# A change to a kernel

A Trainium2 kernel in raw Bass. Each change is traced through the code before it is run; then its result is given, and at the end why.

## The inputs

From the reference program:

~~~python
kernel_name = 'mk_flamingo_gated_d1_seqx_r8_ee8ec2'
~~~

The reference program's inputs, by name, type and shape:

~~~text
x: float32 [32, 128, 128]
ctx_1024: float32 [32, 128, 128]
g_xattn: float32 [1]
g_ffn: float32 [1]
L0_xattn_Wqkv: float32 [128, 384]
L0_xattn_bqkv: float32 [384]
L0_xattn_Wqkv_aux: float32 [128, 384]
L0_xattn_bqkv_aux: float32 [384]
L0_xattn_Wo: float32 [128, 128]
L0_xattn_bo: float32 [128]
L0_xattn_g: float32 [16]
L0_ffn_gate_w: float32 [64, 128]
L0_ffn_gate_bias: float32 [64]
L0_ffn_We_gate: float32 [64, 128, 64]
L0_ffn_We_up: float32 [64, 128, 64]
L0_ffn_We_down: float32 [64, 64, 128]
L0_ffn_Ws_gate: float32 [128, 64]
L0_ffn_Ws_up: float32 [128, 64]
L0_ffn_Ws_down: float32 [64, 128]
~~~

## The kernel

This version passes the check below. Parts that the changes do not touch are left out, as marked.

~~~python
from contextlib import ExitStack
import concourse.bass as bass
from concourse import mybir
F32 = mybir.dt.float32
F32R = mybir.dt.float32r
BF16 = mybir.dt.bfloat16
FP16 = mybir.dt.float16
ALU = mybir.AluOpType
ACT = mybir.ActivationFunctionType
AXX = mybir.AxisListType.X
P = 128
H, DH = 16, 8
PART = 3
Q_AT = (1, 2, 0)
K_AT = (0, 1, 2)
ROWS_S = 6 * DH
SHIFT = 60
# ... lines 18 to 28 stand in the diff
ROUNDS = UNITS // 2
E, F = 64, 64
NG, TG, TK = 8, 4, 8
ROUTE_SCALE = 2.5
LOW, MARK, LOWER, HIGH = -3.0e38, -3.2e38, -3.4e38, 3.0e38
class Map:
    def __init__(self, nc, base, end):
        self.nc, self.at, self.end = nc, base, end
    def __call__(self, name, shape, dt):
        size = {F32: 4, F32R: 4, BF16: 2, FP16: 2}[dt]
        for n in shape[1:]:
            size *= n
        t = self.nc.alloc_sbuf_tensor_at(name, shape, dt, offset=self.at)
        self.at += (size + 31) // 32 * 32
        assert self.at <= self.end, (name, self.at, self.end)
        return t
def wait(eng, sem, value):
    if isinstance(value, int) and value <= 0:
        return
    eng.wait_ge(sem, value)
def wait_tick(nc, sem, value, tick):
    wait(nc.vector, sem, value)
    if not isinstance(value, int):
        nc.vector.tensor_copy(tick[0:1, 1:2], tick[0:1, 0:1])
def build(nc, x, ctx, g_xattn, g_ffn, Wqkv, bqkv, Wqkv_aux, bqkv_aux, Wo, bo, g_head,
          gate_w, gate_bias, We_gate, We_up, We_down, Ws_gate, Ws_up, Ws_down, out):
    NB = x.shape[0]
    CH = 2
    TC = CH * P
    base = (nc.sbuf_base + 63) // 64 * 64
    end = nc.sbuf_usable_end
# ... lines 60 to 65 left out
    with ExitStack() as ctx_:
# ... lines 67 to 102 left out
        cw_base = keep.at
# ... lines 104 to 127 left out
def attention(nc, sem, m, m_cw, psum, v):
# ... lines 129 to 136 left out
    NB, CH, TC = v["NB"], v["CH"], v["TC"]
    gw_in, gbias, xld, g_in, xl_in = v["gw_in"], v["gbias"], v["xld"], v["g_in"], v["xl_in"]
    NC = NB // CH
    BODY = 2 * CH
    LOOPS = NB // BODY
    NST = 3
    NX = 6
    HALF = P // 2
    HH = H // 2
    x2 = [m(f"x2_{i}", [P, CH, P], F32) for i in range(2)]
    late = NC - 3
    stack_q, stack_k = [], []
    for i in range(NST):
        base = m.at
        stack_q.append(m(f"stack_q{i}", [P, HH, CH, P], BF16))
        stack_k.append(m(f"stack_k{i}", [P, HH, CH, 2, P], BF16))
        if i == late % NST:
            m_late = Map(nc, base, m.at)
        if i == (late + 1) % NST:
            hhi_at = base
        if i == (late + 2) % NST:
            hlo_at = base
    kones = m("kones", [P, 4], BF16)
    x_at = m.at
    xin = [m(f"xin{i}", [P, CH, P], F32) for i in range(NX)]
    cin_at = m.at
# ... lines 163 to 171 left out
    xcT_at = m.at
    xcT = [m(f"xcT{i}", [P, 2, TC], F32) for i in range(2)]
# ... lines 174 to 177 left out
    rest = m("rest", [P, TC], F32)
    mid_at = m.at
    V = [m(f"V{i}", [P, 2, CH, H, VW], F32) for i in range(2)]
    prob = [m(f"prob{i}", [P, 2, HPU * P], F32) for i in range(RP)]
    mx = [m(f"mx{i}", [P, 4, HH], F32) for i in range(2)]
    nmax = m("nmax", [P, 8, 2, HH], BF16)
# ... lines 184 to 224 left out
    s_bank, st_bank, o_bank, misc = psum[0:2], psum[2:4], psum[4:6], psum[6:8]
    GR = K * NG
    f_sig_p = s_bank[0][:, 0:K * E]
    f_sc_p = s_bank[0][:, K * E:K * E + 4 * GR].rearrange("p (g e) -> p g e", e=4)
    def spare(first, n):
        return s_bank[1][:, first * GR:(first + n) * GR].rearrange("p (g e) -> p g e", e=n)
    f_top_p, f_low_p, f_mid_b = spare(0, 2), spare(2, 2), spare(4, 2)
    f_tb_p, f_lb_p, f_top_c, f_mid_c, f_pen_p = (spare(6 + n, 1) for n in range(5))
    f_wsum_p = s_bank[1][:, 11 * GR:11 * GR + K]
# ... lines 234 to 247 left out
    qk_ev, ka_ev, v_ev = sem("qk_copied"), sem("ka_copied"), sem("v_ready")
# ... lines 249 to 252 left out
    stk0 = [[sem(f"first_stack_half{a}_loaded{c}") for c in range(CH)] for a in range(2)]
    stk = [[sem(f"stack_half{a}_loaded{i}") for i in range(NST)] for a in range(2)]
    s_mm, mx_ok = sem("scores_for_max"), sem("max_taken")
    nm_neg, nm_hi, nm_ok, nm_mm, nm_ev = (sem(n) for n in (
        "max_negated", "nmax_hi", "nmax_ready", "nmax_transposed", "nmaxT_ready"))
    neg = misc[1][:, P:P + 4 * HH].rearrange("p (e h) -> p e h", h=HH)
    shift, shift_zero = sem("shift_rows_loaded"), sem("shift_rows_cleared")
    stack_clear = sem("stacks_cleared")
    st_mm, p_ok, pv_ok = sem("shifted_scores"), sem("p_ready"), sem("pv_done")
    o_ev, ot_mm, rd_ok, at_ok = sem("o_copied"), sem("o_transposed"), sem("rden_ready"), sem("att_ready")
    at_mm, at_ev, wo_mm = sem("att_transposed"), sem("attT_ready"), sem("wo_done")
    xb_ok, x2_ok = sem("xres_biased"), sem("x2_ready")
    x2_st = v["x2_st"]
    cv_hi, cv_lo = sem("weights_hi_ready"), sem("weights_lo_ready")
    fc_ok, fg_mm, fg_ev = sem("first_consts"), sem("gate_w_transposed"), sem("gate_wT_ready")
    fst_ok, fmv_ok, fvar_ok, frs_ok, fxn_ok = (sem(f"first_{n}") for n in ("stats", "mv", "var", "rstd", "xn"))
    fxt_mm, fhi_ok, fxT_ok, flo_ok = (sem(f"first_{n}") for n in ("x2_transposed", "xhi", "xT", "xlo"))
    flg_mm, fe_ok, fs_ok, frt, frd_ok, frw_ok, fwt_mm = (sem(f"first_{n}") for n in (
        "logits", "exponentials", "sigmoids", "route_step", "route_denominators", "route_weights", "weights_turned"))
    warm_ok = sem("silu_table_warm")
    fwt_ev, fwt_st = sem("first_wT_ready"), sem("first_wT_stored")
    x_v = x.rearrange("(n k) t d -> n t k d", k=CH)
    c_v = ctx.rearrange("(n k) t d -> n t k d", k=CH)
    x2_v = x2d.rearrange("(n k) t d -> n t k d", k=CH)
    q_v = q_d.rearrange("n s (d h) c t -> n (s d) (h c t)", d=DH)
    q0_v = q0_d.rearrange("c s (d h) t -> c (s d) (h t)", d=DH)
    k0_v = k0_d.rearrange("c s (d h) a t -> c (s d) (h a t)", d=DH)
    k_v = k_d.rearrange("n s (d h) c a t -> n (s d) (h c a t)", d=DH)
    SPLITS = 1 + CH
    EACH_E = 10
    FIRST_E = E // LOOPS
    LAST_E = E - FIRST_E - EACH_E * (LOOPS - 3)
    wts_v = wts_d.rearrange("c (p two) t -> c two p t", two=2)
    x2_four = x2d.rearrange("(c k) t d -> c t k d", k=K)
    SPLIT_FROM, LIGHT = 2, NC - 3
    SPLIT_AT = ([(n, c, 0) for n in range(SPLIT_FROM, LIGHT) for c in range(CH)]
# ... lines 289 to 295 stand in the diff
    def pair_lo(q):
        return w_lo[:, :, q, :]
    def pair_hi(q):
        return w_hi[:, q, :, :]
    one = lambda a: a.rearrange("(a n) -> a n", a=1)
    col = lambda a: a.rearrange("(n a) -> n a", a=1)
    def q_of(n):
        own = stack_q[n % NST][:]
        return own if n else own.rearrange("p h c t -> p (h c t)").rearrange("p (c h t) -> p h c t", c=CH, h=HH)
    def k_of(n):
        own = stack_k[n % NST][:]
        return own if n else own.rearrange("p h c a t -> p (h c a t)").rearrange("p (c h a t) -> p h c a t", c=CH, h=HH, a=2)
    def weight_loads(sp):
        sp.dma_start(wqkv[:], v["Wqkv"].rearrange("d (o n) -> d o n", o=3)).then_inc(w_qkv_in, 16)
        sp.dma_start(wqkva[:], v["Wqkv_aux"].rearrange("d (o n) -> d o n", o=3)).then_inc(w_qkv_in, 16)
    def bias_loads(sp):
        turned = lambda a: a.rearrange("(h d a) -> d h a", d=DH, a=1)
        for i, b in enumerate((turned(v["bqkv"][0:P]), turned(v["bqkv"][P:2 * P]), turned(v["bqkv_aux"][P:2 * P]))):
            sp.dma_start(bcol[:, i:i + 1], b, allow_slow_non_contiguous=True).then_inc(c_in, 16)
    def gate_side(eng, a):
        eng.dma_start(gc[:, a:a + 1], v["g_head"].rearrange("(h a b) -> h a b", a=1, b=1).to_broadcast([H, DH, 1])
                      ).then_inc(gate_in, 16)
        bias = (v["bqkv"], v["bqkv_aux"])[a][2 * P:3 * P]
        eng.dma_start(bv[:, a:a + 1], col(bias), allow_slow_non_contiguous=True).then_inc(gate_in, 16)
        eng.dma_start(wo[:, a, :], v["Wo"]).then_inc(wo_in, 16)
    def on_sp(sp):
        def load_x(n):
            wait(sp, x2_ok, CH * (n - NX + 1))
            sp.dma_start(xin[n % NX][:], x_v[n]).then_inc(x_in[n % NX], 16)
            wait(sp, t_ev, n - 1)
# ... lines 326 to 339 left out
        def load_stack_q(n):
            s = n % NST
            wait(sp, st_mm, UNITS * CH * (n - NST + 1))
            wait(sp, q_st[n % 2], 32 * ((n + 1) // 2))
            for half in (1, 0):
                sp.dma_start(stack_q[s][PARTS_AT[half]:PARTS_AT[half] + ROWS_S].rearrange("p h c t -> p (h c t)"),
                             pairs(q_v[n], DH, half, HH * TC)).then_inc(stk[half][s], 16)
        def load_stack_k(n):
            s = n % NST
            wait(sp, st_mm, UNITS * CH * (n - NST + 1))
            wait(sp, k_st[n % 2], 32 * ((n + 1) // 2))
            for half in (1, 0):
                sp.dma_start(stack_k[s][PARTS_AT[half]:PARTS_AT[half] + ROWS_S].rearrange("p h c a t -> p (h c a t)"),
                             pairs(k_v[n], 2 * DH, half, 2 * HH * TC)).then_inc(stk[half][s], 16)
# ... lines 354 to 366 left out
        def load_first(c):
            wait(sp, q_first, 64)
            for half in (1, 0):
                sp.dma_start(q_of(0)[PARTS_AT[half]:PARTS_AT[half] + ROWS_S, :, c].rearrange("p h t -> p (h t)"),
                             pairs(q0_v[c], DH, half, HH * P)).then_inc(stk0[half][c], 16)
            wait(sp, k_first[c], 32)
            for half in (1, 0):
                sp.dma_start(k_of(0)[PARTS_AT[half]:PARTS_AT[half] + ROWS_S, :, c].rearrange("p h a t -> p (h a t)"),
                             pairs(k0_v[c], 2 * DH, half, 2 * HH * P)).then_inc(stk0[half][c], 16)
# ... lines 376 to 420 left out
        def body(g, last):
            for j in range(2):
# ... lines 423 to 425 left out
                if n + 4 < NC:
                    load_x(n + 4)
                if not last:
                    if n == 0:
                        sp.wait_ge(stack_clear, NST)
# ... lines 431 to 434 left out
                elif not last and j == 0:
                    expert_weights(g, 0)
                    expert_weights(g, 1)
                if not last:
# ... lines 439 to 441 left out
                if n + 3 < NC:
# ... lines 443 to 458 left out
        sp.wait_ge(lo_ok, SPLITS * NC)
        for i in range(2):
            sp.wait_ge(q_st[i], 32 * (NC // 2 - 1 + i))
            sp.wait_ge(k_st[i], 32 * (NC // 2 - 1 + i))
# ... lines 463 to 467 left out
        store_x2(NC - 1, 1)
    def on_pool(pool):
# ... lines 470 to 493 left out
        def split(n, half, c):
            e, i = SPLITS * n + half * (c + 1), n % 2
            at = slice(0, TC) if half == 0 else slice(c * TC, (c + 1) * TC)
            src = (full_q[:].rearrange("p c t -> p (c t)"), full_k[:].rearrange("p c a t -> p (c a t)"))[half][:, at]
            hi, mid, low = ((parts_q, parts_k)[half][i][:, (Q_AT, K_AT)[half][s], at] for s in range(PART))
            unit = ones[:, 0:1].to_broadcast([P, TC])
            wait(pool, (qk_ev, ka_ev)[half], n + 1)
            if n == 2 and half == 0:
                wait(pool, q_first, 64)
            elif n == 2:
# ... lines 504 to 514 left out
        def splits(n):
            if 2 < n < NC - 1:
# ... lines 517 to 522 left out
        def clear_shift(b):
            n, c = b // CH, b % CH
            wait(pool, st_mm, UNITS * (b + 1))
            none = zero[64:68, 0:1].unsqueeze(1).to_broadcast([4, HH, P // 2])
            pool.tensor_tensor(q_of(n)[64:68, :, c, :].bitcast(F32), none, none,
# ... lines 528 to 534 left out
        def clear_v(i):
            pool.memset(V[i][:], 0.0).then_inc(v_zero, 1)
            pool.wait_ge(v_zero, 3 * i + 1)
            pool.memset(V[i][:, 0, :, :, DH], 1.0).then_inc(v_zero, 1)
            pool.memset(V[i][:, 1, :, :, 2 * DH + 1], 1.0).then_inc(v_zero, 1)
# ... lines 540 to 577 left out
        def weights_done(n):
            return sum(at[0] <= n for at in SPLIT_AT)
        def body(g, left):
            for j in range(2):
                n, b = 2 * g + j, BODY * g + CH * j
                if 0 < n and b - 1 + CH * NST < NB:
# ... lines 584 to 588 left out
                if n == NC - 2:
                    pool.wait_ge(st_mm, UNITS * b)
# ... lines 591 to 597 left out
                if b + CH * NST < NB:
# ... lines 599 to 601 left out
                if n + 3 < NC:
# ... lines 603 to 607 left out
    def on_act(act):
# ... lines 609 to 618 left out
        def clear_stack_q(i):
            return act.activation(stack_q[i][:].rearrange("p h c t -> p (h c t)").bitcast(F32),
                                  zero[:, 0:1].to_broadcast([P, HH * TC // 2]), ACT.Copy)
        def clear_last_stack():
            act.wait_ge(kones_rows, 1)
            clear_stack_q(NST - 1)
            for a in range(2):
                one_col = kones[:, 2 * a:2 * a + 2].bitcast(F32).unsqueeze(1).unsqueeze(1).to_broadcast([P, HH, CH, P // 2])
                ins = act.activation(stack_k[NST - 1][:, :, :, a, :].bitcast(F32), one_col, ACT.Copy)
# ... lines 628 to 636 left out
        def copy_qk(n):
            wait(act, qk_mm, n + 1)
            wait(act, lo_ok, SPLITS * n)
            for o, t in ((0, full_q[:]), (1, full_k[:, :, 0, :])):
                ins = act.activation(t, misc[0][:, o * TC:(o + 1) * TC].rearrange("p (c t) -> p c t", c=CH),
                                     ACT.Identity, bias=bcol[:, o:o + 1])
            ins.then_inc(qk_ev, 1)
        def copy_first_ka(n):
            wait(act, ka_mm, n + 1)
            act.activation(full_k[:, :, 1, :], misc[0][:, 0:TC].rearrange("p (c t) -> p c t", c=CH),
                           ACT.Identity, bias=bcol[:, 2:3]).then_inc(ka_ev, 1)
        def copy_v(n, i):
            wait(act, v_mm, n + 1)
            for a in range(2):
                c0 = a * (DH + 1)
                ins = act.activation(V[i][:, a, :, :, c0:c0 + DH],
                                     misc[0][:, a * TC:(a + 1) * TC].rearrange("p (c h d) -> p c h d", h=H, d=DH),
                                     ACT.Copy)
            ins.then_inc(v_ev, 1)
        def shift_rows(b):
            wait(act, nm_ev, b + 1)
            act.dma_start(q_of(b // CH)[SHIFT:SHIFT + 8, :, b % CH, :], nmaxT[:]).then_inc(shift, 16)
        def exps(b, r):
            pair = ROUNDS * b + r
            wait(act, st_mm, 2 * (pair + 1))
            wait(act, pv_ok, 2 * (pair + 1 - RP))
            act.activation(prob[pair % RP][:].rearrange("p u k -> p (u k)"), wide[:], ACT.Exp,
                           scale=scale).then_inc(p_ok, 1)
# ... lines 665 to 671 left out
        def copy_o(b, par):
            wait(act, pv_ok, UNITS * (b + 1))
            wait(act, ot_mm, b)
            act.activation(osb[:].rearrange("p u q -> p (u q)"), o_bank[par][:], ACT.Copy).then_inc(o_ev, 1)
        def copy_att(b, par):
            wait(act, at_mm, b + 1)
            wait(act, wo_mm, b)
            act.activation(attT[:].rearrange("p a q -> p (a q)"), o_bank[par][:, 0:2 * P], ACT.Copy).then_inc(at_ev, 1)
        def high_of(q):
            act.activation(pair_hi(q), pair_raw(q), ACT.Copy).then_inc(cv_hi, 1)
        def first_gate():
            act.wait_ge(fg_mm, 1)
            act.activation(gwT[:], misc[0][:, 0:E], ACT.Copy).then_inc(fg_ev, 1)
# ... lines 685 to 695 left out
        def first_exp():
            act.wait_ge(flg_mm, 1)
            act.activation(f_sig[:].rearrange("p k e -> p (k e)"), misc[0][:, 0:K * E], ACT.Exp,
                           scale=-1.0).then_inc(fe_ok, 1)
# ... lines 700 to 714 left out
        copy_v(0, 0)
        evac_t(2, 0)
        clear_last_stack()
        copy_qk(2)
        shift_rows(0)
        def body(g, left):
            last, before_last = left == 0, left == 1
            for k in range(BODY):
                b, n, i, odd = BODY * g + k, 2 * g + k // CH, k // CH, k % CH
                first = b == 0
                more = not (last and i == 1)
                for r in range(ROUNDS):
                    exps(b, r)
                    if r == 0 and not first:
                        copy_o(b - 1, 1 - odd)
                    if (n, odd, r) in SPLIT_AT:
                        q = SPLIT_AT.index((n, odd, r))
                        if 2 * q + 1 < E - LAST_E:
                            act.wait_ge(w_in[0], 16 * 4 * (1 + max(0, -((FIRST_E - 2 * q - 2) // EACH_E))))
                        if q == NP - 1:
                            act.wait_ge(w_zero, 3)
                            act.wait_ge(w_in[1], 16 * 3)
                        if q == (E - LAST_E) // 2:
                            act.wait_ge(w_in[2], 16 * 4)
                        high_of(q)
                    if r == 0 and not (last and k == BODY - 1):
                        shift_rows(b + 1)
                    if last and k == 0:
                        if r < 2:
                            first_norm(r)
# ... lines 745 to 755 stand in the diff
                    if odd and r == 1 and n + 3 < NC:
                        copy_qk(n + 3)
                    if r == 2 and not first:
                        copy_att(b - 1, 1 - odd)
                    if not odd and r == 2 and n + 3 < NC:
                        evac_t(n + 3, 1 - i)
                    if odd and r == 2 and n + 4 < NC:
# ... lines 763 to 769 stand in the diff
        body(LOOPS - 2, 1)
        body(LOOPS - 1, 0)
        act.wait_ge(warm_ok, 1)
        act.activation(warm[:], zero[:], ACT.Silu).then_inc(warm_ok, 1)
        return copy_o, copy_att
    def on_dve(dve):
        nc.vector.memset(nmax[:], 0.0)
        nc.vector.memset(tick[:], 0.0).then_inc(cstep_v, 1)
        def shift_rows_of_k():
            dve.wait_ge(ident_ok, 1)
            by_source = ident[:, SHIFT:SHIFT + 8].rearrange("p (f a s) -> p a f s", f=2, a=2)
            for c in range(4):
                ins = nc.vector.tensor_reduce(kones[:, c:c + 1], by_source[:, c // 2], mybir.AxisListType.XY, ALU.max)
            ins.then_inc(kones_rows, 1)
            dve.wait_ge(kones_rows, 1)
        def clear_stack(i):
            for a in range(2):
                one_col = kones[:, 2 * a:2 * a + 2].bitcast(F32).unsqueeze(1).to_broadcast([P, HH * CH, P // 2])
                ins = nc.vector.tensor_copy(stack_k[i][:].rearrange("p h c a t -> p (h c) a t")[:, :, a, :].bitcast(F32), one_col)
            ins.then_inc(stack_zero, 1)
        def gate_consts():
            dve.wait_ge(cstep_a, 1)
            nc.vector.tensor_scalar(ge[:], ge[:], 1.0, None, ALU.add).then_inc(cstep_v, 1)
            dve.wait_ge(cstep_v, 2)
            nc.vector.reciprocal(gc[:], ge[:]).then_inc(cstep_v, 1)
            dve.wait_ge(cstep_v, 3)
            nc.vector.tensor_scalar(gc[:, 0:1], gc[:, 0:1], -1.0, 1.0, ALU.mult, ALU.add).then_inc(cstep_v, 1)
        def bias_row():
            dve.wait_ge(bo_mm, 1)
            dve.wait_ge(tanh_ok, 2)
            nc.vector.scalar_tensor_tensor(out=bo_row[:], in0=misc[1][:, 0:P], scalar=1.0, in1=bo_row[:],
                                           op0=ALU.mult, op1=ALU.add).then_inc(cstep_v, 1)
            dve.wait_ge(cstep_v, 5)
            nc.vector.tensor_scalar(bo_row[:], bo_row[:], tg_x[:, 0:1], None, ALU.mult).then_inc(bo_ok, 1)
        def norm_sums(n):
            wait(dve, x_in[n % NX], 32 * (n // NX + 1))
            for c in range(CH):
                ins = nc.vector.bn_stats(stats[:, c, :], xin[n % NX][:, c, :])
            ins.then_inc(stats_ok, 1)
        def norm_mean(n):
            wait(dve, stats_ok, n + 1)
            wait(dve, xn_ok, n)
            for c in range(CH):
                ins = nc.vector.bn_aggr(mv[:, c, :], stats[:, c, :])
            ins.then_inc(mv_ok, 1)
        def norm_stats(n):
            norm_sums(n)
            norm_mean(n)
            wait(dve, mv_ok, n + 1)
            nc.vector.tensor_scalar(var[:], mv[:, :, 1], EPS, None, ALU.add).then_inc(var_ok, 1)
        def norm(n):
            wait(dve, rstd_ok, n + 1)
            wait(dve, t_mm, n)
            for c in range(CH):
# ... lines 824 to 836 stand in the diff
            wait(dve, nm_mm, b)
            wait(dve, t_ev, turned)
            nc.vector.tensor_scalar(neg, mx[par][:], -1.0, None, ALU.mult).then_inc(nm_neg, 1)
            wait(dve, nm_neg, b + 1)
            nc.vector.tensor_copy(nmax[:, 0:4, 0, :], neg).then_inc(nm_hi, 1)
            wait(dve, nm_hi, b + 1)
            nc.vector.tensor_tensor(nmax[:, 0:4, 1, :], neg, nmax[:, 0:4, 0, :], ALU.subtract).then_inc(nm_ok, 1)
        def evac_nmax(b):
            wait(dve, nm_mm, b + 1)
            wait(dve, shift, 16 * b)
            nc.vector.tensor_copy(nmaxT[:], misc[1][0:4 * H, 0:P // 2].bitcast(BF16)).then_inc(nm_ev, 1)
        def copy_ka(n):
            wait(dve, ka_mm, n + 1)
            nc.vector.tensor_scalar(full_k[:, :, 1, :], misc[0][:, 0:TC].rearrange("p (c t) -> p c t", c=CH),
                                    bcol[:, 2:3], None, ALU.add).then_inc(ka_ev, 1)
        def normalise(b, par):
            wait(dve, ot_mm, b + 1)
            wait(dve, at_mm, b)
            o = o_bank[par][:].rearrange("q (h e) -> q h e", e=VW)
            nc.vector.reciprocal(rden[:], o[:, :, DH:2 * DH + 2:DH + 1]).then_inc(rd_ok, 1)
            wait(dve, rd_ok, b + 1)
            nc.vector.tensor_tensor(
                att[:].rearrange("q a h d -> q h a d"),
                o[:, :, 0:2 * (DH + 1)].rearrange("q h (a e) -> q h a e", a=2)[:, :, :, 0:DH],
                rden[:].unsqueeze(3).to_broadcast([P, H, 2, DH]), ALU.mult).then_inc(at_ok, 1)
        def residual(b, n, i, odd):
            wait(dve, wo_mm, b + 1)
            wait(dve, xb_ok, n + 1)
            if not odd:
                wait(dve, x2_st[i], 8 * (n - i))
            nc.vector.scalar_tensor_tensor(out=x2[i][:, odd, :], in0=o_bank[odd][:, 0:P], scalar=tg_x[:, 0:1],
                                           in1=xin[n % NX][:, odd, :], op0=ALU.mult, op1=ALU.add).then_inc(x2_ok, 1)
# ... lines 869 to 886 left out
        def first_route(part):
# ... lines 888 to 891 left out
            if part == 0:
                dve.wait_ge(fe_ok, 1)
# ... lines 894 to 896 left out
            if part == 1:
# ... lines 898 to 900 left out
                for h, to in ((0, sp), (1, f_sc_s[:])):
                    tt(to.rearrange("p (k g) e -> p k g e", k=K), logit[:, :, :, h], bias[:, :, :, h],
# ... lines 903 to 977 left out
                tt(f_wnorm[:], f_wsel[:], f_wsum_p.unsqueeze(2).to_broadcast([P, K, E]), ALU.mult).then_inc(frw_ok, 1)
        def split(n, i, half, c):
            e = SPLITS * n + half * (c + 1)
            at = slice(0, TC) if half == 0 else slice(c * TC, (c + 1) * TC)
            src = (full_q[:].rearrange("p c t -> p (c t)"), full_k[:].rearrange("p c a t -> p (c a t)"))[half][:, at]
            rem = rest[:]
            hi, mid, low = ((parts_q, parts_k)[half][i][:, (Q_AT, K_AT)[half][s], at] for s in range(PART))
            wait(dve, (qk_ev, ka_ev)[half], n + 1)
            nc.vector.tensor_copy(hi, src).then_inc(hi_ok, 1)
            wait(dve, hi_ok, e + 1)
            wait(dve, lo_ok, e)
            nc.vector.tensor_tensor(rem, src, hi, ALU.subtract).then_inc(rest_ok, 1)
            wait(dve, rest_ok, e + 1)
            nc.vector.tensor_copy(mid, rem).then_inc(mid_ok, 1)
            wait(dve, mid_ok, e + 1)
            nc.vector.tensor_tensor(low, rem, mid, ALU.subtract).then_inc(lo_ok, 1)
        norm_stats(0)
        norm(0)
        shift_rows_of_k()
        clear_stack(0)
        norm_stats(1)
        norm(1)
        clear_stack(1)
        split(0, 0, 0, 0)
        split(0, 0, 1, 0)
        split(0, 0, 1, 1)
        norm_stats(2)
        split(1, 1, 0, 0)
        norm(2)
        gate_consts()
# ... lines 1008 to 1018 stand in the diff
            last = left == 0
            for k in range(BODY):
                b, n, i, odd = BODY * g + k, 2 * g + k // CH, k // CH, k % CH
# ... lines 1022 to 1039 stand in the diff
                        normalise(b - 1, 1 - odd)
                    if u == 5 and odd and n + 3 < NC:
                        copy_ka(n + 3)
                    if u == 5 and not odd and n + 4 < NC:
# ... lines 1044 to 1054 stand in the diff
                            first_route(part)
        for g in range(LOOPS - 2):
            body(g, 2)
        body(LOOPS - 2, 1)
        body(LOOPS - 1, 0)
        return normalise, residual
    def on_pe(pe):
        def transposes(n, i):
            wait(pe, xn_ok, n + 1)
            wait(pe, x_in[n % NX], 32 * (n // NX + 1))
            for c in range(CH):
                nc.tensor.transpose(misc[1][:, c * P:(c + 1) * P], xn[:, c, :], ident[:])
            for c in range(CH):
                ins = nc.tensor.transpose(misc[1][:, TC + c * P:TC + (c + 1) * P], cin[i][:, c, :], ident[:])
            ins.then_inc(t_mm, 1)
        def project_qk(n, i):
            wait(pe, t_ev, n + 1)
            for o in range(2):
                ins = nc.tensor.matmul(misc[0][:, o * TC:(o + 1) * TC], wqk[:, o, :], xcT[i][:, 0, :],
                                       start=True, stop=True)
            ins.then_inc(qk_mm, 1)
        def project_ka(n, i):
            wait(pe, qk_ev, n + 1)
            nc.tensor.matmul(misc[0][:, 0:TC], wqk[:, 2, :], xcT[i][:, 1, :],
                             start=True, stop=True).then_inc(ka_mm, 1)
        def project_v(n, i, a):
            for c in range(CH):
                o = (a * CH + c) * P
                ins = nc.tensor.matmul(misc[0][:, o:o + P], xcT[i][:, a, c * P:(c + 1) * P],
# ... lines 1084 to 1128 stand in the diff
            wait(pe, o_ev, b + 1)
            for r in range(4):
                ins = nc.tensor.transpose(o_bank[par][:, r * P:(r + 1) * P], osb[:, r, :], ident[:])
            ins.then_inc(ot_mm, 1)
        def turn_att(b, par):
            wait(pe, at_ok, b + 1)
            for a in range(2):
                ins = nc.tensor.transpose(o_bank[par][:, a * P:(a + 1) * P], att[:, a].rearrange("q h d -> q (h d)"),
                                          ident[:])
            ins.then_inc(at_mm, 1)
        def out_proj(b, par):
            wait(pe, at_ev, b + 1)
            o = o_bank[par][:, 0:P]
            nc.tensor.matmul(o, attT[:, 0, :], wo[:, 0, :], start=True, stop=False)
            nc.tensor.matmul(o, attT[:, 1, :], wo[:, 1, :], start=False, stop=True).then_inc(wo_mm, 1)
        def turn_max(b):
            wait(pe, nm_ok, b + 1)
            nc.tensor.transpose(misc[1][:, 0:P // 2].bitcast(BF16),
                                nmax[:].rearrange("p e s h -> p (e s h)"), ident_bf[:]).then_inc(nm_mm, 1)
        def first_turn_gate():
            pe.wait_ge(g_in, 32)
            pe.wait_ge(v_ev, NC - 1)
# ... lines 1151 to 1156 stand in the diff
            ins.then_inc(fxt_mm, 1)
        def first_logits():
            pe.wait_ge(fxT_ok, 1)
            pe.wait_ge(flo_ok, 1)
            for k in range(K):
                ins = nc.tensor.matmul(misc[0][:, k * E:(k + 1) * E], f_xT[:, k * P:(k + 1) * P], gwT[:],
# ... lines 1163 to 1169 stand in the diff
            ins.then_inc(fwt_mm, 1)
        def bias_of_v():
            pe.wait_ge(wo_ok, 4)
            pe.wait_ge(kones_ok, 4)
            for half in range(2):
                ins = nc.tensor.matmul(misc[1][:, 0:P], ones[:], wob[:, half, :], start=half == 0, stop=half == 1)
            ins.then_inc(bo_mm, 1)
        pe.wait_ge(ident_ok, 1)
        transposes(0, 0)
        pe.wait_ge(wqk_ok, 3)
        project_qk(0, 0)
        transposes(1, 1)
        project_ka(0, 0)
        pe.wait_ge(ka_ev, 1)
        project_qk(1, 1)
        project_ka(1, 1)
        pe.wait_ge(ka_ev, 2)
        project_v(0, 0, 0)
# ... lines 1188 to 1203 stand in the diff
            for k in range(BODY):
                b, n, i, odd = BODY * g + k, 2 * g + k // CH, k // CH, k % CH
                first, second = b == 0, b < 2
                more = not (last and i == 1)
# ... lines 1208 to 1225 stand in the diff
                        wait(pe, nm_ev, b + 2)
                        bias_of_v()
                    if r == 2 and not odd and n + 3 < NC:
                        wait(pe, nm_ev, b + 2)
                        if first:
                            pe.wait_ge(bo_ok, 1)
                        transposes(n + 3, 1 - i)
                    if r == 2 and odd and n + 3 < NC:
# ... lines 1234 to 1239 stand in the diff
                        elif not first:
                            weighted(b - 1, 1 - odd, u + UNITS - LAG, n if odd else n - 1, i if odd else 1 - i)
# ... lines 1242 to 1266 stand in the diff
        body(LOOPS - 2, 1)
        body(LOOPS - 1, 0)
        for u in range(LAG):
            weighted(NB - 1, 1, u + UNITS - LAG, NC - 1, 1)
        return turn_o, turn_att, out_proj
    late_tiles = dict(xn=f_xn, xT=f_xT, wT=f_wT, stats=f_stats, mv=f_mv, var=f_var, rstd=f_rstd, mhalf=f_mhalf,
                      sc_s=f_sc_s, top_s=f_top_s, low_s=f_low_s, low_b=f_low_b, tb_s=f_tb_s, lb_s=f_lb_s,
                      low_c=f_low_c, low_d=f_low_d, pen_s=f_pen_s, gs=f_gs, gtop=f_gtop, grest=f_grest,
                      masked=f_masked, best=f_best, rep=f_rep, wsum=f_wsum, negm=f_negm, nshift=f_shift)
    return dict(late_tiles=late_tiles, hhi_at=hhi_at, hlo_at=hlo_at, mid_at=mid_at, x_at=x_at, cin_at=cin_at,
                xcT_at=xcT_at, fwt_ev=fwt_ev, fwt_st=fwt_st, x2_ok=x2_ok, attention_sp=on_sp, attention_pool=on_pool,
                attention_act=on_act, attention_dve=on_dve, attention_pe=on_pe)
def experts(nc, sem, psum, v):
    tick = v["tick"]
    x2d, out, ident, tg_f = v["x2d"], v["out"], v["ident"], v["tg_f"]
    w_lo, w_hi = v["w_lo"], v["w_hi"]
    gwT, wts_d = v["gwT"], v["wts_d"]
    NEX, NP, NB = v["NEX"], v["NP"], v["NB"]
    gbias, xl_in, cw_in, cwb, GP = v["gbias"], v["xl_in"], v["cw_in"], v["cwb"], v["GP"]
    K = 4
    T = K * P
    NCH = NB // K
    LOOPS = NCH // 2
    LAG = 4
    GROUPS = NP // GP
    EPG = E // NG
    RS, RH = 3, 6
    xld = v["xld"]
    t_ = v["late_tiles"]
    xn, xT, wT, stats, mv, var, rstd, mhalf = (t_[n] for n in ("xn", "xT", "wT", "stats", "mv", "var", "rstd", "mhalf"))
# ... lines 1297 to 1300 left out
    def room(at, size):
        return Map(nc, at, at + size)
# ... lines 1303 to 1343 left out
    def on_sp(sp):
# ... lines 1345 to 1366 left out
        def body(g, last):
            for j in range(2):
                c = 2 * g + j
                first = isinstance(c, int) and c == 0
                more = not (last and j == 1)
                for gr in range(2, GROUPS):
                    load_cwb(c, gr, (GROUPS * j + gr) % 2)
                    if gr == F_GROUP:
# ... lines 1375 to 1377 left out
                        if not last:
                            load_norm(c + 2)
                if more:
# ... lines 1381 to 1390 left out
    def on_pool(pool):
# ... lines 1392 to 1405 left out
        def body(g, last):
            for j in range(2):
                c = 2 * g + j
                for q in range(NP):
                    hidden(NP * c + q, q, j, g)
                    if q == P_ROOT and not (last and j == 1):
# ... lines 1412 to 1416 left out
    def on_act(act, copy_o, copy_att):
# ... lines 1418 to 1454 left out
        def body(g, last):
            for j in range(2):
                c = 2 * g + j
                first = isinstance(c, int) and c == 0
                more = not (last and j == 1)
                for q in range(NP):
# ... lines 1461 to 1470 left out
                    if more:
# ... lines 1472 to 1486 left out
    def on_dve(dve, normalise, residual):
# ... lines 1488 to 1508 left out
        def route(c, i, part):
# ... lines 1510 to 1513 left out
            if part == 0:
# ... lines 1515 to 1517 left out
                for h, to in ((0, sp), (1, sc_s[:])):
                    tt(to.rearrange("p (k g) e -> p k g e", k=K), logit[:, :, :, h], bias[:, :, :, h],
# ... lines 1520 to 1613 left out
        def body(g, last):
            for j in range(2):
                c = 2 * g + j
                first = isinstance(c, int) and c == 0
                more = not (last and j == 1)
                for q in range(NP):
# ... lines 1620 to 1629 left out
                    if more:
# ... lines 1631 to 1643 left out
    def on_pe(pe, turn_o, turn_att, out_proj):
# ... lines 1645 to 1669 left out
        def three(bank, w, mh, ml, first, last):
            nc.tensor.matmul(bank, w[0], mh, start=first, stop=False)
            nc.tensor.matmul(bank, w[1], mh, start=False, stop=False)
            return nc.tensor.matmul(bank, w[0], ml, start=False, stop=last)
# ... lines 1674 to 1684 left out
        def body(g, last):
            for j in range(2):
                c = 2 * g + j
                first = isinstance(c, int) and c == 0
                more = not (last and j == 1)
                for q in range(NP):
                    n, k = NP * c + q, NP * j + q
                    if q == P_WT and more:
# ... lines 1693 to 1700 left out
                    if first and q == 2:
                        out_proj(NB - 1, 1)
# ... lines 1703 to 1708 left out
                    elif not first:
                        down(n - LAG, k - LAG, q - LAG + NP, 1 - j)
                    if q == F_TURN and not first:
                        if more:
                            wait(pe, sig_ok, c + 1)
                        turn_y(c - 1)
                    if more:
# ... lines 1716 to 1752 left out
~~~

## The check

Each version is built for the chip and then run in the instruction-level simulator with its race detector on. The run must end, and the outputs must be finite and agree with the reference within bounds. A version can fail by a data race, a semaphore race, a deadlock, NaN or inf, wrong values, a read of memory that it has not written, or a refusal by the build. The simulator fills memory that was never written with NaN and refuses most reads of bytes that still belong to an earlier tile. The race detector takes semaphore waits and drains, with what follows from them, as order. Queue order serves between TensorE's matmuls and transposes, except in the row-tile case below; on another engine it does not order a compute instruction's write after an earlier compute instruction's read, whatever the distance. It also counts as data races, when nothing orders them, two engines on one PSUM bank and 32-partition quadrant, reads included; two matmuls from different row tiles of one tiling mode into one bank and quadrant; and two Pool instructions in which different Q7 cores both read or both write the same 16 partitions, the cores being counted from each operand's start partition. A wait on an engine's compute instruction covers its earlier compute instructions. Most reads of SBUF or PSUM bytes last written under another tensor's name are refused, padding included.

## Change 1, to the kernel above

~~~diff
--- before.py
+++ after.py
@@ -18,11 +18,9 @@
 PARTS_AT = (0, 68)
 SCORE_ROWS = ((0, ROWS_S), (64, 68 + ROWS_S))
 SHIFTED_ROWS = ((0, 64), (64, 68 + ROWS_S))
-S_HEAD = (10, 12, 14, 0, 2, 4, 6, 8)
 VW = 32
 RP = 2
 LAG = 2
-AHEAD = 7
 EPS = 1e-5
 HPU = 4
 UNITS = 2 * H // HPU
@@ -289,7 +287,7 @@
                 + [(n, c, r) for n in range(LIGHT, NC - 1) for c in range(CH) for r in (0, 3)]
                 + [(NC - 1, 0, 1), (NC - 1, 0, 2), (NC - 1, 1, 0)])
     assert len(SPLIT_AT) == NP
-    ROUTE_AT = {(2, 1): (0,), (2, 3): (1, 2), (2, 4): (3, 4, 5), (2, 5): (6, 7), (2, 6): (8, 9), (2, 7): (10, 11), (3, 0): (12, 13)}
+    ROUTE_AT = {(2, 1): (0,), (2, 3): (1, 2), (2, 4): (3, 4, 5), (2, 5): (6, 7), (2, 6): (8, 9), (3, 0): (10, 11), (3, 1): (12,), (3, 2): (13,)}
     STATS_AT = ((2, 5), (2, 7), (3, 1))
     def pair_raw(q):
         return w_raw[:, :, q, :]
@@ -745,11 +743,11 @@
                         if r == 3:
                             first_operand()
                             first_xT()
-                    if last and k == 1 and r == 1:
+                    if last and k == 1 and r == 2:
                         first_exp()
                     if first and r == 1:
                         norm(3)
-                    if (odd, r) == ((1, 3) if last else (0, 1)) and more:
+                    if (odd, r) == (0, 1) and more:
                         if first:
                             act.wait_ge(v_zero, 6)
                         copy_v(n + 1, (i + 1) % 2)
@@ -763,7 +761,7 @@
                         norm(n + 4)
                     if before_last and k == 3 and r == 3:
                         first_gate()
-                    if last and k == 3 and r == 2:
+                    if last and k == 3 and r == 3:
                         first_wT()
         for g in range(LOOPS - 2):
             body(g, 2)
@@ -824,13 +822,12 @@
                 ins = nc.vector.tensor_scalar(xn[:, c, :], xin[n % NX][:, c, :], mv[:, c, 0:1], rstd[:, c:c + 1],
                                               ALU.subtract, ALU.mult)
             ins.then_inc(xn_ok, 1)
-        def maxima(b, par, u):
-            wait(dve, s_mm, UNITS * b + u + 1)
-            if u == 0:
+        def maxima(b, par, r, f):
+            wait(dve, s_mm, 2 * (ROUNDS * b + r) + f + 1)
+            if r == 0 and f == 0:
                 wait(dve, nm_ok, b - 1)
-            f, h = S_HEAD[u] // HH, S_HEAD[u] % HH
-            nc.vector.tensor_reduce(mx[par][:, 2 * f:2 * f + 2, h:h + 2].rearrange("p a h -> p h a"),
-                                    s_bank[u % 2][:].rearrange("p (h a k) -> p h a k", h=2, a=2),
+            nc.vector.tensor_reduce(mx[par][:, 2 * f:2 * f + 2, 2 * r:2 * r + 2].rearrange("p a h -> p h a"),
+                                    s_bank[f].rearrange("p (h a k) -> p h a k", h=2, a=2),
                                     AXX, ALU.max).then_inc(mx_ok, 1)
         def minus_max(b, par, turned):
             wait(dve, mx_ok, UNITS * (b + 1))
@@ -1008,11 +1005,11 @@
         split(1, 1, 1, 0)
         split(1, 1, 1, 1)
         for u in range(UNITS):
-            maxima(0, 0, u)
+            maxima(0, 0, u // 2, u % 2)
         minus_max(0, 0, 3)
         evac_nmax(0)
-        for u in range(AHEAD):
-            maxima(1, 1, u)
+        for u in range(UNITS):
+            maxima(1, 1, u // 2, u % 2)
             if u == 4:
                 copy_ka(2)
         def body(g, left):
@@ -1022,18 +1019,17 @@
                 first = b == 0
                 one_more, two_more = not (last and k == BODY - 1), not (last and k >= BODY - 2)
                 for u in range(UNITS):
-                    if u + AHEAD < UNITS:
-                        if one_more:
-                            maxima(b + 1, 1 - odd, u + AHEAD)
-                    elif two_more:
-                        maxima(b + 2, odd, u + AHEAD - UNITS)
-                    if u == UNITS - AHEAD - 1 and one_more:
+                    if u == 0 and one_more:
                         minus_max(b + 1, 1 - odd, min(n + 3 + odd, NC))
+                    if two_more:
+                        maxima(b + 2, odd, u // 2, u % 2)
                     if u == 1 and one_more:
                         evac_nmax(b + 1)
                     if u == 1 and first:
                         norm_sums(3)
                         norm_mean(3)
+                    if u == 1 and odd and n + 4 < NC:
+                        norm_mean(n + 4)
                     if u == 3 and first:
                         bias_row()
                     if u == 3 and not first:
@@ -1044,11 +1040,9 @@
                         norm_sums(n + 4)
                     if u == 7 and not first:
                         residual(b - 1, *((n, i, 0) if odd else (n - 1, 1 - i, 1)))
-                    if u == 7 and not odd and n + 4 < NC:
-                        norm_mean(n + 4)
                     if left == 1 and (k, u) in STATS_AT:
                         first_stats(STATS_AT.index((k, u)))
-                    if last and k == 0 and u == 7:
+                    if last and k == 1 and u == 1:
                         first_lo()
                     if last and k >= 2:
                         for part in ROUTE_AT.get((k, u), ()):
@@ -1084,45 +1078,53 @@
                                        (wqkv, wqkva)[a][:, 2, :], start=True, stop=True)
             if a == 1:
                 ins.then_inc(v_mm, 1)
-        def scores(b, u, j):
+        def head_of(r, j):
+            f, e = j % 2, j // 2
+            return HH * f + 2 * (r ^ f) + e
+        def scores(b, r, e, f):
             n, c, s = b // CH, b % CH, b // CH % NST
-            h = S_HEAD[u] + j
-            if (c == 0 or n == 0) and j == 0 and u in (0, 3):
+            if (c == 0 or n == 0) and r == 0 and e == 0:
                 if n == 0:
-                    wait(pe, stk0[h // HH][c], 32)
+                    wait(pe, stk0[f][c], 32)
                 else:
-                    wait(pe, stk[h // HH][s], 32 * ((n - 1) // NST + 1 if s else n // NST))
-            if u == 0 and j == 0:
+                    wait(pe, stk[f][s], 32 * ((n - 1) // NST + 1 if s else n // NST))
+            if r == 0 and e == 0 and f == 0:
                 wait(pe, shift_zero, CH if n == NST else b - CH * NST + 1)
-            if j == 0:
-                wait(pe, mx_ok, UNITS * b + u - 1)
-            at = slice(*SCORE_ROWS[h // HH])
-            ins = nc.tensor.matmul(s_bank[u % 2][:, j * TC:(j + 1) * TC], q_of(n)[at, h % HH, c, :],
-                                   k_of(n)[at, h % HH, c].rearrange("p a t -> p (a t)"), start=True, stop=True)
-            if j == 1:
+            if e == 0:
+                wait(pe, mx_ok, 2 * (ROUNDS * b + r) - 1 + f)
+            at = slice(*SCORE_ROWS[f])
+            ins = nc.tensor.matmul(s_bank[f][:, e * TC:(e + 1) * TC], q_of(n)[at, 2 * r + e, c, :],
+                                   k_of(n)[at, 2 * r + e, c].rearrange("p a t -> p (a t)"), start=True, stop=True)
+            if e == 1:
                 ins.then_inc(s_mm, 1)
+        def round_of_scores(b, r):
+            for e in range(2):
+                for f in range(2):
+                    scores(b, r, e, f)
         def shifted(b, u, j):
             n, c = b // CH, b % CH
-            a, h = u % 2, (u // 2) * HPU + j
+            a, r = u % 2, u // 2
+            f, e, at_half = j % 2, j // 2, head_of(r, j) % HH
             if u == 0 and j == 0:
                 wait(pe, shift, 16 * (b + 1))
-            if j == 0 and u % 2 == 0:
-                wait(pe, p_ok, ROUNDS * b + u // 2)
-            at = slice(*SHIFTED_ROWS[h // HH])
-            ins = nc.tensor.matmul(st_bank[u % 2][:, j * P:(j + 1) * P], k_of(n)[at, h % HH, c, a, :],
-                                   q_of(n)[at, h % HH, c, :], start=True, stop=True)
+            if j == 0 and a == 0:
+                wait(pe, p_ok, ROUNDS * b + r)
+            at = slice(*SHIFTED_ROWS[f])
+            ins = nc.tensor.matmul(st_bank[f][:, (2 * a + e) * P:(2 * a + e + 1) * P], k_of(n)[at, at_half, c, a, :],
+                                   q_of(n)[at, at_half, c, :], start=True, stop=True)
             if j == HPU - 1:
                 ins.then_inc(st_mm, 1)
         def weighted(b, par, u, n, i):
-            a, h0 = u % 2, (u // 2) * HPU
+            a, r = u % 2, u // 2
             if u == 0:
                 wait(pe, v_ev, n + 1)
                 wait(pe, x2_ok, b - 1)
             if u % 2 == 0:
                 wait(pe, p_ok, ROUNDS * b + u // 2 + 1)
             for j in range(HPU):
-                ins = nc.tensor.matmul(o_bank[par][VW * j:VW * (j + 1), (u // 2) * P:(u // 2 + 1) * P],
-                                       V[i][:, a, par, h0 + j, :], prob[(ROUNDS * b + u // 2) % RP][:, u % 2, j * P:(j + 1) * P],
+                h = head_of(r, j)
+                to = o_bank[par][VW * (h % HPU):VW * (h % HPU + 1), (h // HPU) * P:(h // HPU + 1) * P]
+                ins = nc.tensor.matmul(to, V[i][:, a, par, h, :], prob[(ROUNDS * b + u // 2) % RP][:, j % 2, (2 * a + j // 2) * P:(2 * a + j // 2 + 1) * P],
                                        start=a == 0, stop=a == 1)
             ins.then_inc(pv_ok, 1)
         def turn_o(b, par):
@@ -1151,6 +1153,7 @@
             nc.tensor.transpose(misc[0][:, 0:E], gw_in[:], ident[0:E, 0:E]).then_inc(fg_mm, 1)
         def first_turn_x():
             pe.wait_ge(fg_ev, 1)
+            pe.wait_ge(v_ev, NC)
             pe.wait_ge(fxn_ok, 2)
             for k in range(K):
                 ins = nc.tensor.transpose(misc[0][:, k * P:(k + 1) * P], f_xn[:, k, :], ident[:])
@@ -1163,7 +1166,7 @@
                                        start=True, stop=True)
             ins.then_inc(flg_mm, 1)
         def first_turn_w():
-            pe.wait_ge(v_ev, NC)
+            pe.wait_ge(fe_ok, 1)
             pe.wait_ge(frw_ok, 1)
             for k in range(K):
                 ins = nc.tensor.transpose(misc[0][0:E, k * P:(k + 1) * P], f_wnorm[:, k, :], ident[:])
@@ -1188,16 +1191,14 @@
         project_v(0, 0, 1)
         wait(pe, t_ev, 2)
         transposes(2, 0)
-        for u in range(UNITS):
-            scores(0, u, 0)
-            scores(0, u, 1)
+        for r in range(ROUNDS):
+            round_of_scores(0, r)
         pe.wait_ge(v_ev, 1)
         project_qk(2, 0)
         turn_max(0)
-        for u in range(AHEAD):
-            scores(1, u, 0)
-            scores(1, u, 1)
-            if u == 3:
+        for r in range(ROUNDS):
+            round_of_scores(1, r)
+            if r == 1:
                 project_ka(2, 0)
         def body(g, left):
             last, before_last = left == 0, left == 1
@@ -1208,18 +1209,10 @@
                 one_more, two_more = not (last and k == BODY - 1), not (last and k >= BODY - 2)
                 for r in range(ROUNDS):
                     for u in (2 * r, 2 * r + 1):
-                        if u + AHEAD < UNITS:
-                            ahead = (b + 1, u + AHEAD) if one_more else None
-                        else:
-                            ahead = (b + 2, u + AHEAD - UNITS) if two_more else None
-                        shifted(b, u, 0)
-                        if ahead:
-                            scores(*ahead, 0)
-                        shifted(b, u, 1)
-                        shifted(b, u, 2)
-                        if ahead:
-                            scores(*ahead, 1)
-                        shifted(b, u, 3)
+                        for j in range(HPU):
+                            shifted(b, u, j)
+                    if two_more:
+                        round_of_scores(b + 2, r)
                     if r == 1 and not first:
                         turn_o(b - 1, 1 - odd)
                     if r == 1 and first:
@@ -1234,6 +1227,8 @@
                         project_ka(n + 3, 1 - i)
                     if r == 2 and not first:
                         turn_att(b - 1, 1 - odd)
+                    if r == 3 and not first:
+                        out_proj(b - 1, 1 - odd)
                     for u in (2 * r, 2 * r + 1):
                         if u >= LAG:
                             weighted(b, odd, u - LAG, n, i)
@@ -1242,25 +1237,20 @@
                     if r == 0 and odd and n + 3 < NC:
                         wait(pe, v_ev, n + 2)
                         project_qk(n + 3, 1 - i)
-                    if (odd, r) == ((1, 2) if last else (0, 0)) and more:
-                        if last:
-                            pe.wait_ge(fe_ok, 1)
-                        else:
-                            wait(pe, ka_ev, min(n + 3, NC))
+                    if (odd, r) == (0, 0) and more:
+                        wait(pe, ka_ev, min(n + 3, NC))
                         project_v(n + 1, (i + 1) % 2, 0)
                         project_v(n + 1, (i + 1) % 2, 1)
                     if r == 0 and one_more:
                         wait(pe, nm_ev, b + 1)
                         turn_max(b + 1)
-                    if r == 3 and not first:
-                        out_proj(b - 1, 1 - odd)
                     if before_last and k == 3 and r == 2:
                         first_turn_gate()
                     if last and k == 0 and r == 2:
                         first_turn_x()
-                    if last and k == 1 and r == 0:
+                    if last and k == 1 and r == 1:
                         first_logits()
-                    if last and k == 3 and r == 1:
+                    if last and k == 3 and r == 2:
                         first_turn_w()
         for g in range(LOOPS - 2):
             body(g, 2)
~~~

### Trace

1. Hunks in order.
 - Constants: `S_HEAD` and `AHEAD` go.
 - `ROUTE_AT`: the late route parts move into k=3.
 - ACT: `first_exp` moves to k=1 r=2; `copy_v` in the last body moves from (odd 1, r 3) to (0, 1); `first_wT` moves to r=3. All touch `misc[0]`.
 - DVE `maxima(b, par, r, f)`: `s_bank[f]`, `mx`, `s_mm`, `mx_ok`.
 - DVE prologue and body: eight maxima of block 1 ahead, then `maxima(b + 2, ...)`; `norm_mean(n + 4)` moves to odd u=1; `first_lo` moves to k=1 u=1.
 - PE `scores`, `shifted`, `weighted`: heads regrouped by half f; `s_bank[f]`, `st_bank[f]`, `o_bank`, `prob`.
 - PE `first_turn_x` gains a wait on `v_ev`; `first_turn_w` waits on `fe_ok`.
 - PE prologue and body: whole rounds of scores; `out_proj` ahead of `weighted` in r=3; `project_v` in the last body moves from (1, 2) behind `fe_ok` to (0, 0) behind `ka_ev`; `first_logits` and `first_turn_w` one round later.

2. Score counts. `UNITS` is 8, `ROUNDS` 4. One round issues e0f0, e0f1, e1f0 (inc), e1f1 (inc), so the count for (b, r, f) is 2(4b+r)+f+1, which is what `maxima` waits for. Before overwriting `s_bank[f]`, the maximum of round r-1 with the same f must be done: 2(4b+r-1)+f+1 = 2(4b+r)-1+f, as written. For b=0, r=0 the values are -1 and 0, skipped. For b=1, r=0 they are 7 and 8, all of block 0. This closes.

3. Could two row tiles meet in one bank? `ROWS_S` is 48: f=0 uses rows 0:48 (scores) or 0:64 (shifted), f=1 uses 64:116. The bank is chosen by f in both functions, so concurrent row tiles write different banks. Closed by `s_bank[f]` and `st_bank[f]`.

4. Head mapping. `head_of(r, j)`: r=0 gives 0, 10, 1, 11; r=1 gives 2, 8, 3, 9; r=2 gives 4, 14, 5, 15; r=3 gives 6, 12, 7, 13. All 16 appear once, and each round's h%4 covers 0..3, so each output quadrant holds one open group. The group opens with `start=a == 0` in u=2r and closes in 2r+1 before the next round starts in that quadrant, so no clearing of bits cuts a sum. `shifted` writes bank f, block 2a+e; `weighted` reads `prob[...][:, j % 2, (2 * a + j // 2) * P...]`, the same place. `exps` waits 2(pair+1), both units of a round, and `shifted` waits `p_ok` 4b+r before reusing either bank. Values hold.

5. `mx` layout: index 2f+a, half-head 2r+e, as the scores place them. `minus_max(b + 1)` at u=0 needs `mx_ok` 8(b+2), all issued in the preceding trip. `maxima(b + 2)` waits `nm_ok` b+1, which is `minus_max(b)`. Closed.

6. Stack loads: at r=0, e=0 each f waits on its own `stk0[f][c]` or `stk[f][s]`; `shift_zero` is waited by the first matmul. Same totals as before, all heads behind them.

7. Moved `norm_mean(n + 4)`: it waits `stats_ok` n+5 and `xn_ok` n+4. The result reaches ACT `norm(n + 4)`, at odd r=2, and DVE u=1 does not depend on it. The next `norm_sums` rewrites `stats` at the next even u=5; between them `wait(dve, nm_neg, b + 1)` in `minus_max` waits for a later DVE instruction, which covers the read. Closed.

8. Can `out_proj` before `weighted` in r=3 block? It needs `at_ev` from ACT `copy_att(b - 1)` at r=2, behind `exps(b, 2)`. That needs `pv_ok` 2(4b+1), given by PE in r=1. No cycle.

9. Now `misc[0]` near the end. Let b' be the last block of `body(LOOPS - 2, 1)` (k=3). PE at r=2 issues `first_turn_gate`, writing `misc[0][:, 0:E]` with `fg_mm`. ACT reads it in `first_gate`: `act.activation(gwT[:], misc[0][:, 0:E], ACT.Copy).then_inc(fg_ev, 1)`, called at k=3, r=3, after `exps(b', 3)`.
 The next PE writer of `misc[0]` is now `project_v(n + 1, ...)` in the last body at k=0, r=0, with n=NC-2. It writes columns 0:512, covering the 64 that ACT reads. Does PE wait for that read?

10. PE waits from `first_turn_gate` to that `project_v`, all printed:
 - r=3: `p_ok` 4b'+3 (`exps(b', 2)`); `mx_ok` (DVE maxima); `at_ev` for b'-1 (`copy_att` at ACT r=2). All their ACT sources precede `first_gate`.
 - r=0 of b=b'+1: `shift` 16(b+1), from a DMA that ACT issued at r=0 of b'; `p_ok` 4b, which is `exps(b', 3)`, issued ahead of `first_gate` in the same r=3 trip; `mx_ok` for the maxima of b+1, done by DVE in b'; `shift_zero`, behind `st_mm`; then `weighted(b - 1, ...)` with `p_ok` 4b again.
 - `wait(pe, ka_ev, min(n + 3, NC))`: with n=NC-2 this is NC, reached by `copy_ka(NC - 1)` in chunk NC-4, long before.
 `project_v` itself contains no wait.

11. Does any of these imply `fg_ev`? `p_ok` 4b is the latest ACT event seen, and `first_gate` follows it on ACT; a wait covers only earlier instructions. The DVE maxima wait on `s_mm` and `nm_ok`, not on `gwT`. The first PE wait on `fg_ev` is in `first_turn_x`, k=0 r=2, two rounds later; the next `p_ok` (4b+1) comes at r=1, also later. Before the change `project_v` for this chunk sat at k=1, r=2, behind `fe_ok` and after `first_turn_x`, so the removed wait had carried the order.

12. So a PE write and an ACT read of the same bank, quadrants and columns are unordered. The Trainium skill's PSUM page says such an access is not arbitrated and must be guarded by bank × quadrant.

13. Remaining places. `copy_v` at (0, 1) follows `v_mm`, and the old `V[1]` was last read by PE ahead of `project_v`. `first_turn_x` now waits `v_ev` NC, so it is ordered after `copy_v`. `first_logits` at k=1 r=1 waits `flo_ok`, from DVE u=1, with no cycle. Route parts start at k=2 and the last scores are in k=1. These close.

14. Forecast: scheduling terminates and the head arithmetic agrees. The fault is in step 11: `project_v(NC - 1)` overwrites `misc[0]` with nothing ordering it after `first_gate`'s read. The missing order does not depend on timing, so the race detector should report a data race on PSUM.

Verdict before the run: it fails with a data race (chance of passing: 4 in 100).

### Result

The version failed with a data race.

~~~text
PsumBankConflict: PSUM bank conflict (core 0): PE WRITE(bank4) and the earlier Activation READ(bank4) both use PSUM bank 6, partitions 0-31, and nothing orders them: the earlier instruction is Activation instruction #344 and engine PE is only synchronized with Activation instructions through #342.
Prior Instruction I-3610 : ACT Activation wait:S[gate_w_transposed]>=1 out=[dt.float32@gwT_62_set:[[64, 128], [1, 64]]] in=[dt.float32@bank4_set+1024:[[2048, 128], [1, 64]], 0, 1, 0] func=ActivationFunctionType.Copy  update:S[gate_wT_ready]++1
Current Instruction I-12116 :  PE Matmult wait:S[ka_copied]>=16 out=[dt.float32@bank4_set+1024:[[2048, 128], [1, 128]]] in=[dt.float32@wqkv_111_set+256:[[384, 128], [1, 128]], dt.float32@xcT1_91_set:[[512, 128], [1, 128]]] start_tensor_calc=True stop_tensor_calc=True tile_size=(128, 128) tile_position=(0, 0) 
~~~

## Trying a fix

Step 11 found it: PE #I-12116, the last body's `project_v(n + 1, ...)`, overwrites PSUM bank 6 unordered after ACT #344 (I-3610, `first_gate`); PE knows ACT only through #342. A repair can supply `fg_ev` 1 there; `first_turn_x` waits too late.

~~~diff
--- before.py
+++ after.py
@@ -1240,4 +1240,6 @@
                     if (odd, r) == (0, 0) and more:
                         wait(pe, ka_ev, min(n + 3, NC))
+                        if last:
+                            pe.wait_ge(fg_ev, 1)
                         project_v(n + 1, (i + 1) % 2, 0)
                         project_v(n + 1, (i + 1) % 2, 1)
~~~

The wait puts `first_gate`'s read ahead of both `project_v` calls. It adds no cycle: ACT reaches `first_gate` after `exps` of the block before, whose scores PE has already issued, and `fg_mm` is given two rounds earlier. The later users of `misc[0]` follow `v_ev` NC, `flo_ok` and `fe_ok`. The remaining risk is a second fault in the moved late steps whose tiles stand in left-out lines. Chance of passing: 86 in 100.

The patched version passed the check.

The pass confirms that the data race is gone and that no second fault showed in the check; the patched version was not run on a chip. The patch cures the fault and keeps `project_v` at its new place. It only holds PE at that place, with the projection and what follows it on the queue, until `first_gate` is done. The wait on `fg_ev` in `first_turn_x` is now redundant. Moving this `project_v` alone behind `first_turn_x` would deadlock: `first_turn_x` now waits on `v_ev` NC, which `copy_v` gives only after this projection. That wait would have to move too, and this would take back part of the change.

## Why change 1 failed

The deciding rule stands on the Trainium skill's PSUM page: two engines on one bank and quadrant must be ordered by semaphore. Before the change, `project_v` came after `first_turn_x`, whose `pe.wait_ge(fg_ev, 1)` covered the read.

A chip would be exposed too: the page says that a collision raises an error and corrupts readers, and a late read would copy projection values into `gwT`. No chip run shows it.

The trace in hindsight. The forecast was right, by the true cause; steps 9 to 12 decided it.

Step 10 is false in "all printed": it omits `wait(pe, stk[f][s], ...)`, met in k=0, r=0 because block b+2 has c == 0. Those are SP loads of stacks and give no order after `first_gate`.

Step 11 is false in "the removed wait had carried the order": `first_turn_x` at k=0, r=2 already waited on `fg_ev`, and `fe_ok` only repeated it.

Step 2 is false in "all of block 0" for the value 7: it leaves out block 0's eighth maximum, that of r=3, f=1. It is still enough, because f=0 needs only its own bank's last maximum, which is the seventh.

In step 13 the route parts and `first_lo` rest partly on left-out lines. The patched version's pass settles those, and the moves in steps 2 to 8, for the checker, though no run tested them alone. The trace named no second fault.

To carry over. When a PSUM write is moved earlier on the PE queue, list the other engines' reads and writes of that bank and the same quadrants that may still be pending at the new place. Check that a wait already met there covers, directly or through another engine's waits, a compute instruction at or after each of them.
